# Four cross-attention layers, each followed by a routed or quantized feed-forward layer

A Trainium2 kernel in Tile, and a series of changes to it. Each change is traced through the code, then its result is given.

The 2048 tokens stay in SBUF as sixteen residual tiles `xs[i]` of 128 tokens, handled in `NB = 4` blocks, and every layer adds an attention to 77 context rows and then a feed-forward result in place. In the first and last feed-forward layer, `route` places the two expert picks of each token into 39 pieces of 128 slots: 15 tiles of two pieces and 9 tiles of one, whose rows are gathered and returned by indirect DMAs through DRAM. TensorE accumulates into four "mm" and two "mm2" PSUM slots, VectorE and ScalarE evacuate them, and large weights pass through three "wbig" slots. Loads, transposes, first products and the pending `rest` of the job before are interleaved in program order. Tile derives all waits and slot releases from the accesses.

## The kernel

This version passes the check below. Parts that the changes do not touch are left out, as marked.

~~~python
from contextlib import ExitStack
import concourse.bass as bass
import concourse.tile as tile
from concourse import bass_isa, mybir
from concourse._compat import with_exitstack
from concourse.masks import make_identity
F32 = mybir.dt.float32
BF16 = mybir.dt.bfloat16
I32 = mybir.dt.int32
U8 = mybir.dt.uint8
AF = mybir.ActivationFunctionType
ALU = mybir.AluOpType
AX = mybir.AxisListType
PSUM = bass.MemoryType.PSUM
DRAM = bass.MemoryType.DRAM
P = 128
D = 256
NT = 2048
NTI = 16
NB = 4
TB = 512
NK = 77
NK1 = NK + 1
NH = 16
DH = 16
NST = 8
NEG = -3.0e38
MAGIC = 12582912.0
LN_EPS = 1e-5
Q_EPS = 1e-8
WBIG = 4096
W3 = 768
W2 = 1152
NQ0, NF0, NH0 = 39, 15, 9
Y0 = 5120
COL = {"q0": 0, "k0": 1, "q1": 2, "k1": 3, "q2": 4, "qs2": 5, "k2": 6, "ks2": 7, "q3": 8, "k3": 9}
ROW = {"v0": 0, "o0": 1, "v1": 2, "v2": 3, "o2": 4, "v3": 5, "o3": 6}
MATS = (("q", "k", "v", "o"), ("q", "k", "v"), ("q", "qs", "k", "ks", "v", "o"), ("q", "k", "v", "o"))
# ... lines 39 to 42 left out
):
    nc = tc.nc
    V, S, G, T = nc.vector, nc.scalar, nc.gpsimd, nc.tensor
    const = ctx.enter_context(tc.tile_pool(name="const", bufs=1))
    xpool = ctx.enter_context(tc.tile_pool(name="xres", bufs=1))
    hpool = ctx.enter_context(tc.tile_pool(name="hT", bufs=1))
    wpool = ctx.enter_context(tc.tile_pool(name="wbig", bufs=3))
    apool = ctx.enter_context(tc.tile_pool(name="aw", bufs=1))
    lnp = ctx.enter_context(tc.tile_pool(name="ln", bufs=3))
    gp = ctx.enter_context(tc.tile_pool(name="gate", bufs=2))
    gs1 = ctx.enter_context(tc.tile_pool(name="gatestate", bufs=1))
    dram = ctx.enter_context(tc.tile_pool(name="dram", bufs=1, space=DRAM))
    psA = ctx.enter_context(tc.tile_pool(name="psA", bufs=4, space=PSUM))
    psB = ctx.enter_context(tc.tile_pool(name="psB", bufs=2, space=PSUM))
    def mm(name, dt=F32, cols=512):
        return psA.tile([P, cols], dt, tag="mm", name=name)
    def mm2(name):
        return psB.tile([P, 2, 512], F32, tag="mm2", name=name)
    xs = []
    def load_x(j):
        xb = xpool.tile([P, 4, D], F32, tag=f"x{j}", name=f"x{j}")
# ... lines 64 to 67 left out
    for b in range(2):
        ct = const.tile([NK, D], F32, tag=f"ctx{b}", name=f"ctx{b}")
# ... lines 70 to 72 left out
    def load_attn(l):
        n = len(MATS[l])
        w = apool.tile([P, 6, 2, D], F32, tag="aw", name=f"aw{l}")
# ... lines 76 to 79 left out
        r = apool.tile([P, 2, D], F32, tag="arow", name=f"arow{l}")
# ... lines 81 to 91 left out
    def prefetch(k):
        while len(big_tiles) <= min(k, len(big) - 1):
            n = len(big_tiles)
            w = wpool.tile([P, WBIG], F32, tag="wbig", name=f"wbig_{n}")
            nc.sync.dma_start(out=w[:, 0 : big[n].shape[1]], in_=big[n])
            big_tiles.append(w)
    def weights(k, to=len(big) - 1):
        prefetch(min(k + 2, to))
        return big_tiles[k]
# ... lines 101 to 103 left out
    cols = const.tile([P, len(COL), 2], F32, tag="cols", name="cols")
    nc.scalar.dma_start(out=cols.rearrange("p n c -> p (n c)"), in_=bcol)
    bc = const.tile([P, 24 + D], F32, tag="bc", name="bc")
    nc.scalar.dma_start(out=bc, in_=bcast.partition_broadcast(P))
    ident = const.tile([P, P], F32, tag="ident", name="ident")
    make_identity(nc, ident)
    ident16 = const.tile([P, P], BF16, tag="ident16", name="ident16")
    V.tensor_copy(ident16, ident)
    ones = const.tile([P, P], F32, tag="ones", name="ones")
    G.memset(ones, 1.0)
    nhalf = const.tile([P, NB], F32, tag="nhalf", name="nhalf")
    G.memset(nhalf, -0.5)
    headmask = const.tile([P, 8], F32, tag="headmask", name="headmask")
# ... lines 117 to 124 left out
    parity = const.tile([P, 2], F32, tag="parity", name="parity")
    for i in range(2):
        V.tensor_reduce(parity[:, i : i + 1], headmask[:, i::2], AX.X, ALU.add)
    def heads_of(nm, n, ap, axes):
        sel = const.tile([P, n], F32, tag=nm, name=nm)
# ... lines 130 to 135 left out
    pick4 = const.tile([P, 4, NK1], BF16, tag="pick4", name="pick4")
    G.memset(pick4[:, :, NK:NK1], 0.0)
    V.tensor_copy(pick4[:, :, 0:NK], hsel4.unsqueeze(2).to_broadcast([P, 4, NK]))
    ones2 = const.tile([NK1, 2, 2 * DH], F32, tag="ones2", name="ones2")
    G.memset(ones2, 0.0)
    last = const.tile([NK1, 1], F32, tag="last", name="last")
# ... lines 142 to 147 left out
    tg = const.tile([P, 8], F32, tag="tg", name="tg")
    S.activation(tg, bc[:, 16:24], AF.Tanh)
    ctxT = const.tile([P, 2, 2 * NK], F32, tag="ctxT", name="ctxT")
# ... lines 151 to 156 left out
    def tables():
        nonlocal gw, b13_sb, b2_sb, b1q_sb, ones16, earlier, earlier16, pick, iota_c, tokid, tile128, rev
        nonlocal iota_p, iota_r, iota_t0, place3, within, iota_2p, tile256
        scratch = tc.alloc_tile_pool(name="scratch", bufs=1)
        gw = const.tile([P, 2, 32], F32, tag="gw", name="gw")
        nc.scalar.dma_start(out=gw.rearrange("p n c -> p (n c)"), in_=gatew)
        b13_sb = const.tile([P, 9, 2, 2, 4], F32, tag="b13", name="b13_sb")
        nc.scalar.dma_start(out=b13_sb.rearrange("p e w a i -> p (e w a i)"), in_=b13)
        b2_sb = const.tile([9, D], F32, tag="b2", name="b2_sb")
        nc.scalar.dma_start(out=b2_sb, in_=b2all)
        b1q_sb = const.tile([P, 8], F32, tag="b1q", name="b1q_sb")
        nc.scalar.dma_start(out=b1q_sb, in_=b1q)
        ones16 = const.tile([P, P], BF16, tag="ones16", name="ones16")
        G.memset(ones16, 1.0)
        earlier = const.tile([P, P], F32, tag="earlier", name="earlier")
# ... lines 172 to 175 left out
        earlier16 = const.tile([P, P], BF16, tag="earlier16", name="earlier16")
        V.tensor_copy(earlier16, earlier)
        hsel = heads_of("hsel", NH, ident[:, NK : NK + 3 * NH].rearrange("p (s h) -> p h s", h=NH), AX.X)
        pick = const.tile([P, NH, NK1], BF16, tag="pick", name="pick")
# ... lines 180 to 184 left out
        def iota_f(name, shape, pattern, base, mult):
            ii = scratch.tile(shape, I32, tag=name + "_i", name=name + "_i")
            G.iota(ii, pattern=pattern, base=base, channel_multiplier=mult)
            ff = const.tile(shape, F32, tag=name, name=name)
# ... lines 189 to 196 left out
        def pairs_of(nm, nf, nh):
            it = const.tile([P, nf + nh], F32, tag=nm, name=nm)
# ... lines 199 to 204 left out
        within = const.tile([P, 16, NTI], F32, tag="within", name="within")
        G.memset(within, 1.0)
        G.memset(within[:, :, 0:1], 0.0)
        iota_2p = const.tile([P, 2], F32, tag="iota_2p", name="iota_2p")
        for k in range(2):
            V.tensor_scalar(iota_2p[:, k : k + 1], iota_p, 2.0, float(k), ALU.mult, ALU.add)
        tile256 = const.tile([P, NTI], F32, tag="tile256", name="tile256")
        V.tensor_scalar(tile256, tile128, 2.0, float(Y0), ALU.mult, ALU.add)
        for l, src, dt in ((2, mask2.bitcast(U8), U8), (3, mask3, I32)):
            raw = scratch.tile([P, NST, NK], dt, tag=f"mraw{l}", name=f"mraw{l}")
            nc.scalar.dma_start(out=raw, in_=src.rearrange("(s p k) -> p s k", p=P, k=NK))
            add = const.tile([P, NST, NK], BF16, tag=f"madd{l}", name=f"madd{l}")
# ... lines 217 to 220 left out
            left = const.tile([P, NST], F32, tag=f"left{l}", name=f"left{l}")
# ... lines 222 to 228 left out
    def layernorm(j, tagp, hT, each=None):
        mv = lnp.tile([P, NB, 2], F32, tag="mv", name=f"mv_{tagp}_{j}")
        for k in range(4):
            st = lnp.tile([P, 6], F32, tag="st", name=f"st_{tagp}_{j}_{k}")
            V.bn_stats(st, xs[4 * j + k])
            V.bn_aggr(mv[:, k, :], st)
        ve = lnp.tile([P, NB], F32, tag="ve", name=f"ve_{tagp}_{j}")
        V.tensor_scalar(ve, mv[:, :, 1], LN_EPS, None, ALU.add)
        rs = lnp.tile([P, NB], F32, tag="rs", name=f"rs_{tagp}_{j}")
        G.tensor_tensor(rs, ve, nhalf, ALU.pow)
        pts = [mm(f"hTp_{tagp}_{j}_{dc}") for dc in range(2)]
        for k in range(4):
            h = lnp.tile([P, D], F32, tag="h", name=f"h_{tagp}_{j}_{k}", bufs=4)
# ... lines 242 to 250 left out
    def new_hT(j, tagp):
        return hpool.tile([P, 2, TB], F32, tag=f"hT{j}", name=f"hT_{tagp}_{j}")
    def bcl(ap, n):
        return ap.unsqueeze(2).to_broadcast([ap.shape[0], ap.shape[1], n])
    def bcm(ap, n):
        return ap.unsqueeze(1).to_broadcast([ap.shape[0], n, ap.shape[1]])
    def first_max(vals, n, oh, nm, pool=gp):
        nb = vals.shape[1]
        m = pool.tile([P, nb], F32, tag=f"fm_m{nb}", name=f"fm_m_{nm}")
        V.tensor_reduce(m, vals, AX.X, ALU.max)
        s = pool.tile([P, nb, n], F32, tag=f"fm_s{nb}_{n}", name=f"fm_s_{nm}")
# ... lines 262 to 265 left out
    def two_max(vals, n, sel, nm, first=None, second=None, pool=gp):
        nb = vals.shape[1]
        a = pool.tile([P, nb, n], F32, tag=f"tm_a{nb}_{n}", name=f"tm_a_{nm}") if first is None else first
        first_max(vals, n, a, nm + "a", pool)
        rest = pool.tile([P, nb, n], F32, tag=f"tm_r{nb}_{n}", name=f"tm_r_{nm}")
        V.scalar_tensor_tensor(rest, a, NEG, vals, ALU.mult, ALU.add)
        oh = pool.tile([P, nb, n], F32, tag=f"tm_o{nb}_{n}", name=f"tm_o_{nm}") if second is None else second
        first_max(rest, n, oh, nm + "b", pool)
        V.tensor_tensor(sel, a, oh, ALU.add)
    def gate_logits(j, hT, off, n, nm, pl=None):
        pl = mm(f"lg_{nm}_{j}") if pl is None else pl
        for k in range(4):
            for dc in range(2):
                T.matmul(
                    pl[:, k * n : (k + 1) * n], lhsT=hT[:, dc, k * P : (k + 1) * P],
                    rhs=gw[:, dc, off : off + n], start=(dc == 0), stop=(dc == 1),
                )
        return pl[:, 0 : NB * n].rearrange("p (k n) -> p k n", n=n)
# ... lines 284 to 297 left out
    def value(l, w, b):
# ... lines 299 to 304 left out
        return pv
    def project(w, m, hT, ec, nm):
        pq = mm(nm)
        for dc in range(2):
# ... lines 309 to 313 left out
    def heads_attention(l, ahead=None, behind=None):
        scale = 1.0 if l == 2 else 1.0 / 4.0
        with ExitStack() as st:
            ap1 = st.enter_context(tc.tile_pool(name=f"at1_{l}", bufs=1))
            yield
            w = attn_w.pop(l)
            if l == 2:
                rk = ap1.tile([P, 2, NK], F32, tag="ropek", name="ropek_sb")
                nc.scalar.dma_start(out=rk, in_=rope.rearrange("p (a s) -> p a s", a=2)[:, :, 0:NK])
            kT = ap1.tile([P, 2, 2 * NK], F32, tag="kT", name=f"kT{l}")
            pk = keys(l, "k", w, "k")
            if l == 2:
                pks = keys(l, "ks", w, "ks")
                for ec in range(2):
                    for b in range(2):
# ... lines 329 to 332 left out
                        ks = ap1.tile([P, NK], F32, tag="ks", name=f"ks_{ec}_{b}")
# ... lines 334 to 340 left out
            kz = ap1.tile([P, 2, 2, 2, NK1], F32, tag="kz", name=f"kz{l}")
# ... lines 342 to 347 left out
            for b in range(2):
                kb = ap1.tile([P, 2, 8, NK], F32, tag=f"kbd{b}", name=f"kbd{l}_{b}")
# ... lines 350 to 354 left out
                va = ap1.tile([NK1, NH, 2 * DH], F32, tag=f"va{b}", name=f"va{l}_{b}")
# ... lines 356 to 366 left out
            madd = ap1.tile([P, NST, P], BF16, tag="madd", name=f"maddt{l}")
# ... lines 368 to 371 left out
            if l == 2:
                rp = wpool.tile([P, 2, NST * P], F32, tag="wbig", name="rope_sb")
                nc.scalar.dma_start(out=rp.rearrange("p a s -> p (a s)"), in_=rope)
            ap2 = st.enter_context(tc.tile_pool(name=f"at2_{l}", bufs=2))
            ap3 = st.enter_context(tc.tile_pool(name=f"at3_{l}", bufs=3))
            ap4 = st.enter_context(tc.tile_pool(name=f"at4_{l}", bufs=4))
# ... lines 378 to 385 left out
            def queries(j, ec):
                hT = hTs[j]
                if ec == 0:
                    qTs[j] = ap3.tile([P, 2, TB], F32, tag="qT", name=f"qT{l}_{j}")
                qT = qTs[j]
                pq = project(w, "q", hT, ec, f"q{l}_{j}_{ec}")
                if l == 2:
# ... lines 393 to 397 left out
                    qs = ap1.tile([P, TB], F32, tag="qs", name=f"qss_{j}_{ec}")
# ... lines 399 to 402 left out
            def maxima(j, k):
                i = 4 * j + k
                b, sq = i // NST, i % NST
                if k == 0:
                    nms[j] = ap2.tile([P, 4, 4, 2, 2], F32, tag="nm", name=f"nm{l}_{j}")
# ... lines 408 to 440 left out
            def turned(j):
                sq = (4 * j) % NST
                pm = mm(f"mT{l}_{j}", BF16, 1024)
                for k in range(4):
                    T.transpose(pm[:, k * P : (k + 1) * P], madd[:, sq + k, :], ident16)
                MTs[j] = ap2.tile([P, TB], BF16, tag="MT", name=f"MT{l}_{j}")
                S.copy(MTs[j], pm[:, 0:TB])
            def probabilities(j, ec, i):
# ... lines 449 to 465 left out
                pT = ap4.tile([NK1, 4, TB], F32, tag="pT", name=f"pT{l}_{j}_{ec}_{i}")
# ... lines 467 to 469 left out
            def combine(j, ec):
# ... lines 471 to 482 left out
                rz = ap1.tile([P, TB], F32, tag="rz", name=f"rz{l}_{j}_{ec}")
                V.reciprocal(rz, pz)
                if ec == 0:
                    atTs[j] = ap2.tile([P, 2, TB], F32, tag="atT", name=f"atT{l}_{j}")
                V.tensor_tensor(atTs[j][:, ec, :], pa, rz, ALU.mult)
            def finish(j):
                for k in range(4):
# ... lines 490 to 496 left out
                    V.scalar_tensor_tensor(xs[i], po[:, 0:D], tg[:, l : l + 1], xs[i], ALU.mult, ALU.add)
            def has(step, j, *rest):
                if 0 <= j < NB:
                    step(j, *rest)
# ... lines 501 to 535 left out
    def whole_attention(l, st):
        w = attn_w.pop(l)
        scale = 1.0 / 16.0
        ap1 = st.enter_context(tc.tile_pool(name=f"at1_{l}", bufs=1, side="right"))
        ap3 = st.enter_context(tc.tile_pool(name=f"at3_{l}", bufs=3, side="right"))
        kT = ap1.tile([P, 2, 2 * NK], F32, tag="kT", name=f"kT{l}")
# ... lines 542 to 545 left out
        for b in range(2):
            vb = ap1.tile([NK, D], F32, tag=f"v{b}", name=f"vs{l}_{b}")
# ... lines 548 to 554 left out
        def queries(j):
            qTs[j] = ap3.tile([P, 2, TB], F32, tag="qT", name=f"qT{l}_{j}")
# ... lines 557 to 559 left out
        def scores(j):
# ... lines 561 to 569 left out
            mx = ap3.tile([P, 4], F32, tag="mx", name=f"mx{l}_{j}")
            V.tensor_reduce(mx, sc, AX.X, ALU.max)
            pr = ap3.tile([P, 4, NK], F32, tag="pr", name=f"pr{l}_{j}", bufs=2)
            V.tensor_tensor(pr, sc, bcl(mx, NK), ALU.subtract)
            S.activation(pr, pr, AF.Exp, scale=scale)
            den = ap3.tile([P, 4], F32, tag="den", name=f"den{l}_{j}")
# ... lines 576 to 579 left out
        def turned(j):
            pp = mm(f"pp{l}_{j}")
            for k in range(4):
                T.transpose(pp[:NK, k * P : (k + 1) * P], prs[j][:, k, :], ident)
            prs[j] = ap3.tile([NK, TB], F32, tag="pT", name=f"pT{l}_{j}", bufs=2)
            S.copy(prs[j], pp[:NK, :])
# ... lines 586 to 594 left out
    def route(nm, pool, pool2, oh, nf, nh, per, low, high):
        nti = oh[0].shape[1]
        n8i = 8 * nti
        def small(tag, shape, dt=F32):
            return pool.tile(shape, dt, tag=f"r_{tag}", name=f"r_{tag}_{nm}")
# ... lines 600 to 624 left out
        over = small("over", [P, 1])
        V.tensor_scalar(over, uptop[:, 7:8], 2.0, -2.0 * nf, ALU.mult, ALU.add)
        V.tensor_scalar(over, over, 0.0, None, ALU.max)
        ends, oddat, diff = (small(t, [P, 8]) for t in ("ends", "oddat", "diff"))
        V.tensor_scalar(ends, pair, 2.0 * P, None, ALU.mult)
        V.tensor_tensor(oddat, uptoo, odd, ALU.subtract)
        V.tensor_scalar(oddat, oddat, over, 2.0 * nf, ALU.add, ALU.add)
        V.scalar_tensor_tensor(oddat, oddat, float(P), ends, ALU.mult, ALU.subtract)
# ... lines 633 to 671 left out
        for n in range(0, nn, per):
            grp = slice(n, n + per)
            k, i = n // nti, n % nti
            a = pool2.tile([P, per, P], BF16, tag="r_a", name=f"r_a_{nm}_{n}")
            V.tensor_tensor(a, bcm(iota_c, per), bcl(rr[:, grp], P), ALU.is_equal)
            b = pool2.tile([P, 2, per, nq], BF16, tag="r_b", name=f"r_b_{nm}_{n}")
# ... lines 678 to 680 left out
            for u in range(per):
# ... lines 682 to 684 left out
                )
        slotf = small("slotf", [P, nq])
        V.tensor_reduce(slotf, ps[:, 0 : 2 * nq].rearrange("p (s q) -> p q s", s=2), AX.X, ALU.add)
        return row, slotf, wrow
    def mixed(nf, nh):
        return sorted(range(nf + nh), key=lambda t: ((t + 0.5) / nf, 0) if t < nf else ((t - nf + 0.5) / nh, 1))
    NE, C, NF = 16, 128, 8
    h1_dram = dram.tile([NT, D], F32, tag="h_dram", name="h_dram")
    eo1_dram = dram.tile([NE * C, D], F32, tag="eo_dram", name="eo_dram")
    oh1 = gs1.tile([P, NTI, NE], BF16, tag="oh1", name="oh1")
    place1 = gs1.tile([P, NTI, 2, NE], BF16, tag="place1", name="place1")
    wgt1 = gs1.tile([P, NTI], F32, tag="wgt1", name="wgt1")
    row1 = gs1.tile([P, NTI], I32, tag="row1", name="row1")
# ... lines 698 to 703 left out
    def gate1(j):
        pl = gate_logits(j, hT1[j], 8, NE, "f1")
        lg = gp.tile([P, NB, NE], F32, tag="g1l", name=f"g1l_{j}")
# ... lines 707 to 711 left out
        m = gp.tile([P, NB], F32, tag="g1m", name=f"g1m_{j}")
# ... lines 713 to 718 left out
    def shared_first(n):
        wsh[n] = wpool.tile([P, 4096], F32, tag="wbig", name=f"w0s_{n}")
        nc.sync.dma_start(
            out=wsh[n], in_=wbig0[8 * P * 4096 : 9 * P * 4096].rearrange("(r f) -> r f", f=4096)
        )
    def ffn0(st1):
        h_dram = dram.tile([NT, D], F32, tag="h0_dram", name="h0_dram")
        eo_dram = dram.tile([NQ0 * P, D], F32, tag="eo0_dram", name="eo0_dram")
        with ExitStack() as st:
            f1 = st.enter_context(tc.tile_pool(name="f0a", bufs=1))
            f2 = st.enter_context(tc.tile_pool(name="f0b", bufs=2))
            f3 = st.enter_context(tc.tile_pool(name="f0c", bufs=3))
# ... lines 731 to 734 left out
            def shared_rest(n):
                w = f3.tile([P, W2], F32, tag="w02", name=f"w02s_{n}")
                nc.scalar.dma_start(out=w, in_=w2rows[rest0 + 8 * P : rest0 + 9 * P])
                wsh[n] = wsh[n], w
            shared_rest(0)
            hTs = []
            oh = [f1.tile([P, NTI, 8], F32, tag=f"oh{k}", name=f"oh0_{k}") for k in range(2)]
            wk = f1.tile([P, 2, NTI], F32, tag="wk", name="wk0")
            def keep(i, h):
                nc.sync.dma_start(out=h_dram[i * P : (i + 1) * P, :], in_=h)
            for j in range(NB):
# ... lines 746 to 750 left out
                m = gp.tile([P, NB], F32, tag="g0m", name=f"g0m_{j}")
                V.tensor_reduce(m, lg, AX.X, ALU.max)
                sc = gp.tile([P, NB, 8], F32, tag="g0s", name=f"g0s_{j}")
# ... lines 754 to 758 left out
                bi = gp.tile([P, NB, 8], F32, tag="g0b", name=f"g0b_{j}")
                V.tensor_tensor(bi, sc, bcm(bc[:, 0:8], NB), ALU.add)
                sel = gp.tile([P, NB, 8], F32, tag="g0sel", name=f"g0sel_{j}")
                two_max(bi, 8, sel, f"f0_{j}", oh[0][:, blk, :], oh[1][:, blk, :])
                comb = gp.tile([P, NB, 9], F32, tag="g0c", name=f"comb_{j}")
# ... lines 764 to 766 left out
                for k in range(2):
                    wt = gp.tile([P, NB, 8], F32, tag="g0w", name=f"g0w_{j}_{k}")
                    V.tensor_tensor(wt, comb[:, :, 0:8], oh[k][:, blk, :], ALU.mult)
                    V.tensor_reduce(wk[:, k, blk], wt, AX.X, ALU.add)
                for k in range(4):
                    pc = mm(f"cT_{j}_{k}")
                    T.transpose(pc[:9, 0:P], comb[:, k, :], ident)
                    cT = f2.tile([9, P], F32, tag="cT", name=f"cTs_{j}_{k}")
# ... lines 775 to 784 left out
            def hidden(w13, bias, rhs, n, hid, nm):
                per = TB // n
                for ic in range(4):
                    if ic % per == 0:
                        g = f2.tile([P, per, n], F32, tag="ug", name=f"ug{nm}_{ic}")
                        li = f2.tile([P, per, n], F32, tag="ul", name=f"ul{nm}_{ic}")
                    if per > 1:
                        pa = mm2(f"h{nm}_{ic}")
                        both = [pa[:, a, 0 : 2 * n].rearrange("p (w t) -> p w t", w=2) for a in range(2)]
                    else:
                        both = [mm2(f"h{nm}_{ic}_{a}") for a in range(2)]
                    for a, u in enumerate((g, li)):
                        for wi in range(2):
                            for dc in range(2):
                                T.matmul(
                                    both[a][:, wi, :], lhsT=w13[:, dc, wi, a, ic * P : (ic + 1) * P], rhs=rhs(dc),
                                    start=(dc == 0), stop=(dc == 1),
                                )
                        uu = u[:, ic % per, :]
                        S.activation(uu, both[a][:, 0, :], AF.Identity, bias=bias[:, 0, a, ic : ic + 1])
                        V.scalar_tensor_tensor(
                            uu, both[a][:, 1, :], bias[:, 1, a, ic : ic + 1], uu, ALU.add, ALU.mult
                        )
                    if ic % per == per - 1:
                        part = hid[:, ic - per + 1 : ic + 1, :]
                        V.tensor_scalar(g, g, 7.0, None, ALU.min)
                        S.activation(part, g, AF.Sigmoid, scale=1.702)
                        V.tensor_scalar(li, li, -7.0, 7.0, ALU.max, ALU.min)
                        V.tensor_tensor(g, g, part, ALU.mult)
                        V.scalar_tensor_tensor(part, li, 1.0, g, ALU.add, ALU.mult)
                    yield
            loaded, turned = {}, {}
            nt = NF0 + NH0
            order = mixed(NF0, NH0)
            def pieces(t):
                return range(2 * t, 2 * t + 2) if t < NF0 else range(NF0 + t, NF0 + t + 1)
            def load(t):
                def fetch(out, src, at):
                    G.indirect_dma_start(
                        out=out, out_offset=None, in_=src, in_offset=bass.IndirectOffsetOnAxis(ap=at, axis=0),
                    )
                xg = []
                for s, q in enumerate(pieces(t)):
                    x1 = f3.tile([P, D], F32, tag="xg0", name=f"xg0_{t}_{s}", bufs=4)
                    fetch(x1, h_dram, slot[:, q : q + 1])
                    xg.append(x1)
                w13 = wpool.tile([P, 4096], F32, tag="wbig", name=f"w0_{t}")
                fetch(w13, w13rows, wrow[:, t : t + 1])
                w2 = f3.tile([P, W2], F32, tag="w02", name=f"w02_{t}")
                fetch(w2, w2rows, wrow2[:, t : t + 1])
                loaded[t] = views(w13, w2), xg
            def turn(t):
                xgT = f2.tile([P, 2, 2 * P], F32, tag="xgT0", name=f"xgT0s_{t}")
                n = len(pieces(t)) * P
                px = mm(f"xgT0_{t}")
                pxv = px.rearrange("p (c t) -> p c t", c=2)
                for s in range(n // P):
                    for dc in range(2):
                        T.transpose(
                            pxv[:, dc, s * P : (s + 1) * P], loaded[t][1][s][:, dc * P : (dc + 1) * P], ident
                        )
                V.tensor_copy(xgT[:, :, 0:n], pxv[:, :, 0:n])
                turned[t] = xgT
            def shared(j):
                w13, w2, bias = views(*wsh[j // 2])
                hid = f2.tile([P, 4, TB], F32, tag="hid", name=f"hid_s_{j}")
                def rest():
                    for k in range(4):
                        i = 4 * j + k
                        po = mm(f"eo_s_{i}")
                        for ic in range(4):
                            T.matmul(
                                po[:, 0:D], lhsT=hid[:, ic, k * P : (k + 1) * P], rhs=w2[:, ic, :],
                                start=(ic == 0), stop=(ic == 3),
                            )
                        V.scalar_tensor_tensor(xs[i], po[:, 0:D], tg[:, 4:5], xs[i], ALU.mult, ALU.add)
                return hidden(w13, bias, lambda dc: hTs[j][:, dc, :], TB, hid, f"s_{j}"), rest
            def routed(t):
                (w13, w2, bias), _ = loaded[t]
                n = len(pieces(t)) * P
                hid = f2.tile([P, 4, 2 * P], F32, tag="hidr", name=f"hid_r_{t}")[:, :, 0:n]
                def rest():
                    po = mm(f"eo0_{t}")
                    eo = f2.tile([P, 2, D], F32, tag="eo0", name=f"eo0s_{t}")
                    for s, q in enumerate(pieces(t)):
                        for ic in range(4):
                            T.matmul(
                                po[:, s * D : (s + 1) * D], lhsT=hid[:, ic, s * P : (s + 1) * P], rhs=w2[:, ic, :],
                                start=(ic == 0), stop=(ic == 3),
                            )
                    S.copy(eo[:, 0 : n // P].rearrange("p s d -> p (s d)"), po[:, 0 : n // P * D])
                    q = pieces(t)[0]
                    nc.sync.dma_start(
                        out=eo_dram[q * P : q * P + n, :].rearrange("(s p) d -> p s d", p=P), in_=eo[:, 0 : n // P]
                    )
                return hidden(w13, bias, lambda dc: turned[t][:, dc, 0:n], n, hid, f"r_{t}"), rest
            row, slotf, wrow = route("f0", f1, f2, oh, NF0, NH0, 2, iota_p.to_broadcast([P, 2]), tile128)
            slot = f1.tile([P, NQ0], I32, tag="slot", name="slot0")
            V.tensor_copy(slot, slotf)
            wrow2 = f1.tile([P, nt], I32, tag="wrow2", name="wrow2")
            V.tensor_scalar(wrow2, wrow, rest0, None, ALU.add)
            jobs = [(shared, 0), (shared, 1)] + [(routed, t) for t in order]
            left = None
            for n, (job, arg) in enumerate(jobs):
                if n == 0:
                    load(order[0])
                    load(order[1])
                steps, rest = job(arg)
                for ic, _ in enumerate(steps):
                    if ic == 0 and left is not None:
                        left()
                    if ic == 1 and n + 1 < len(jobs) and jobs[n + 1][0] is routed:
                        turn(jobs[n + 1][1])
                left = rest
                if job is routed:
                    at = order.index(arg) + 2
                    if at < nt:
                        load(order[at])
                    elif at == nt:
                        shared_first(1)
                        shared_rest(1)
            def gathered(j):
                for i in range(4 * j, 4 * j + 4):
                    for k in range(2):
                        ga = lnp.tile([P, D], F32, tag="h", name=f"ga0_{i}_{k}", bufs=4)
                        G.indirect_dma_start(
                            out=ga, out_offset=None, in_=eo_dram,
                            in_offset=bass.IndirectOffsetOnAxis(ap=row[:, k * NTI + i : k * NTI + i + 1], axis=0),
                        )
                        V.scalar_tensor_tensor(xs[i], ga, wk[:, k, i : i + 1], xs[i], ALU.mult, ALU.add)
            s2, rest2 = shared(2)
            next(s2)
            left()
            prefetch(1)
            gathered(0)
# ... lines 920 to 961 left out
    def combine1(j):
        for i in range(4 * j, 4 * j + 4):
            ga = lnp.tile([P, D], F32, tag="h", name=f"ga_{i}", bufs=4)
# ... lines 965 to 969 left out
    def ffn1(meanwhile):
        with ExitStack() as st:
            f1 = st.enter_context(tc.tile_pool(name="f1a", bufs=1))
            f2 = st.enter_context(tc.tile_pool(name="f1c", bufs=2))
            f3 = st.enter_context(tc.tile_pool(name="f1b", bufs=3))
# ... lines 975 to 979 left out
            tot = f1.tile([P, NE, NTI], F32, tag="tot", name="tots")
            V.tensor_copy(tot, ptot[:, 0 : NTI * NE].rearrange("p (i e) -> p e i", e=NE))
            run = f1.tile([P, NE, NTI], F32, tag="run", name="run")
# ... lines 983 to 987 left out
            base = f1.tile([P, NTI, NE], F32, tag="base", name="base")
# ... lines 989 to 993 left out
            loc = f1.tile([P, NTI], F32, tag="loc", name="loc")
            V.tensor_reduce(loc, base, AX.X, ALU.add)
            at = f1.tile([P, NTI, C], BF16, tag="atc", name="atc")
# ... lines 997 to 1005 left out
            slotf = f1.tile([P, NE], F32, tag="slotf", name="slotf")
            V.tensor_reduce(slotf, pslot[:, 0 : 2 * NE].rearrange("p (s e) -> p e s", s=2), AX.X, ALU.add)
            slot = f1.tile([P, NE], I32, tag="slot", name="slot")
            V.tensor_copy(slot, slotf)
            xgs, xgTs, hs = {}, {}, {}
            def fetch(e):
                xgs[e] = f3.tile([P, D], F32, tag="xg", name=f"xg_{e}", bufs=4)
# ... lines 1013 to 1016 left out
            def turn(e):
                pt = mm(f"xgT_{e}")
                for dc in range(2):
                    T.transpose(pt[:, dc * P : (dc + 1) * P], xgs[e][:, dc * P : (dc + 1) * P], ident)
                xgTs[e] = f3.tile([P, 2, C], F32, tag="xgT", name=f"xgTs_{e}")
                V.tensor_copy(xgTs[e].rearrange("p c t -> p (c t)"), pt[:, 0 : 2 * C])
            def first(e):
# ... lines 1024 to 1032 left out
                hs[e] = f2.tile([P, 2, 512], F32, tag="hh", name=f"hh_{e}")
                S.activation(hs[e][:, 0, :], ph[:, 0, :], AF.Relu)
                V.tensor_scalar(hs[e][:, 1, :], ph[:, 1, :], 0.0, None, ALU.max)
            def second(e):
# ... lines 1037 to 1043 left out
                eo = f3.tile([P, D], F32, tag="eo", name=f"eos_{e}")
# ... lines 1045 to 1048 left out
            ok = f1.tile([P, NTI], F32, tag="ok", name="ok")
# ... lines 1050 to 1052 left out
            rowf = f1.tile([P, NTI], F32, tag="rowf", name="rowf")
# ... lines 1054 to 1071 left out
    def quant2():
        w2p, wt = q2["pool"], weights(big_at[2])
        tmp = tc.alloc_tile_pool(name="f2q", bufs=2)
        def quant_w(src, n, m, nm):
            mx = w2p.tile([P, n], F32, tag=f"wm{nm}", name=f"wm{nm}")
            V.tensor_reduce(mx, src, AX.X, ALU.max, apply_absolute_value=True)
            V.tensor_scalar(mx, mx, Q_EPS, None, ALU.max)
            sw = w2p.tile([P, n], F32, tag=f"sw{nm}", name=f"sw{nm}")
            V.tensor_scalar(sw, mx, 1.0 / 127.0, None, ALU.mult)
            V.reciprocal(mx, sw)
            qT = w2p.tile([P, m // P, n * P], BF16, tag=f"wq{nm}", name=f"wq{nm}")
            per = min(m, 512) // P
            for r in range(n):
                for c0 in range(0, m // P, per):
                    part = src[:, r, c0 * P : (c0 + per) * P]
                    t = tmp.tile([P, per * P], F32, tag="t", name=f"wt{nm}_{r}_{c0}")
                    V.tensor_scalar(t, part, mx[:, r : r + 1], MAGIC, ALU.mult, ALU.add)
                    q = tmp.tile([P, per * P], BF16, tag="q", name=f"wi{nm}_{r}_{c0}", bufs=4)
# ... lines 1090 to 1101 left out
        for c in range(2):
            dg = tmp.tile([P, P], F32, tag="dg", name=f"dg_{c}")
            V.tensor_scalar(dg, ident, sw2[:, c : c + 1], None, ALU.mult)
            T.matmul(ps2[:, c * P : (c + 1) * P], lhsT=ones, rhs=dg, start=True, stop=True)
        s2row = w2p.tile([P, D], F32, tag="s2row", name="s2row")
        V.tensor_copy(s2row, ps2[:, 0:D])
        q2["row"] = s2row
        q2["max"] = w2p.tile([P, NTI], F32, tag="rmax", name="rmax")
        tmp.release()
    def norm2(j):
        if j == 0:
            q2["h"] = wpool.tile([P, NTI, D], F32, tag="wbig", name="h2")
        h2, blk = q2["h"], slice(4 * j, 4 * j + 4)
        mv = lnp.tile([P, NB, 2], F32, tag="mv", name=f"mv_f2_{j}")
        for k in range(4):
            st = lnp.tile([P, 6], F32, tag="st", name=f"st_f2_{j}_{k}")
            V.bn_stats(st, xs[4 * j + k])
            V.bn_aggr(mv[:, k, :], st)
        ve = lnp.tile([P, NB], F32, tag="ve", name=f"ve_f2_{j}")
        V.tensor_scalar(ve, mv[:, :, 1], LN_EPS, None, ALU.add)
        rs = lnp.tile([P, NB], F32, tag="rs", name=f"rs_f2_{j}")
# ... lines 1123 to 1128 left out
    def ffn2(meanwhile):
        with ExitStack() as st:
            f1 = st.enter_context(tc.tile_pool(name="f2a", bufs=1))
            f2 = st.enter_context(tc.tile_pool(name="f2b", bufs=2))
            w1q, w2q = q2["w1"], q2["w2"]
            def quant_scale(mx, nm):
                al = f1.tile([P, 1], F32, tag=f"al{nm}", name=f"al{nm}")
                G.partition_all_reduce(al, mx, P, bass_isa.ReduceOp.max)
                V.tensor_scalar(al, al, Q_EPS, 1.0 / 255.0, ALU.max, ALU.mult)
                inv = f1.tile([P, 1], F32, tag=f"inv{nm}", name=f"inv{nm}")
                V.reciprocal(inv, al)
                return al, inv
            mx = f1.tile([P, 1], F32, tag="mx1", name="mx1")
            V.tensor_reduce(mx, q2["max"], AX.X, ALU.max)
            s_in, inv = quant_scale(mx, "1")
            b2 = f1.tile([P, D], F32, tag="b2", name="b2q")
# ... lines 1145 to 1159 left out
            for p in range(2):
                xq = f1.tile([P, 2, 2, TB], BF16, tag=f"xq{p}", name=f"xq_{p}")
                for u in range(2):
                    t = f2.tile([P, 2, TB], F32, tag="t", name=f"xt_{p}_{u}")
# ... lines 1164 to 1166 left out
                if p == 0:
                    sc1 = f1.tile([P, 8], F32, tag="sc1", name="sc1")
                    V.tensor_scalar(sc1, q2["s1"], s_in, None, ALU.mult)
                    bq1 = f1.tile([P, 8], F32, tag="bq1", name="bq1")
# ... lines 1171 to 1174 left out
            hmax = f1.tile([P, 2, 8], F32, tag="hmax", name="hmax")
            hs = {}
            for p in range(2):
                for fc in range(8):
                    if fc % 4 == 0:
                        hs[p, fc // 4] = (
                            f1.tile([P, 4, 2 * TB], F32, tag="h2", name=f"h2_{p}_{fc // 4}") if (p, fc) == (1, 0)
                            else wpool.tile([P, 4, 2 * TB], F32, tag="wbig", name=f"h2_{p}_{fc // 4}")
# ... lines 1183 to 1197 left out
            def integers(n):
                p, at = n // 4, n % 4 * 2 * P
                hq = f2.tile([P, 8, 2 * P], BF16, tag="q", name=f"hq_{n}")
                for g in range(2):
                    t = f2.tile([P, 4, 2 * P], F32, tag="t", name=f"ht_{n}_{g}")
# ... lines 1203 to 1205 left out
            less = f1.tile([P, 1], F32, tag="less", name="less")
            G.memset(less, -MAGIC)
            hqs = {0: integers(0)}
            sc2 = f1.tile([P, D], F32, tag="sc2", name="sc2")
            V.tensor_scalar(sc2, q2["row"], s_h, None, ALU.mult)
            bq2 = f1.tile([P, D], F32, tag="bq2", name="bq2")
# ... lines 1212 to 1215 left out
            for n in range(NTI // 2):
# ... lines 1217 to 1226 left out
                y = f2.tile([P, 2, D], F32, tag="y", name=f"y2_{n}")
# ... lines 1228 to 1232 left out
    h3_dram = dram.tile([NT, D], F32, tag="h3_dram", name="h3_dram")
    y3_dram = dram.tile([Y0 + 2 * NT, D], F32, tag="y3_dram", name="y3_dram")
    rows3 = []
    def norm3(j):
        if not rows3:
            rows3.append(wpool.tile([P, NTI, D], F32, tag="wbig", name="h3"))
            rows3.append(wpool.tile([P, WBIG], F32, tag="wbig", name="w3sh"))
# ... lines 1240 to 1244 left out
        mv = lnp.tile([P, NB, 2], F32, tag="mv", name=f"mv_f3_{j}")
        for k in range(4):
            st = lnp.tile([P, 6], F32, tag="st", name=f"st_f3_{j}_{k}")
            V.bn_stats(st, xs[4 * j + k])
            V.bn_aggr(mv[:, k, :], st)
        ve = lnp.tile([P, NB], F32, tag="ve", name=f"ve_f3_{j}")
        V.tensor_scalar(ve, mv[:, :, 1], LN_EPS, None, ALU.add)
        rs = lnp.tile([P, NB], F32, tag="rs", name=f"rs_f3_{j}")
# ... lines 1253 to 1260 left out
    def ffn3():
        h3, wsh = rows3
        nt = NF0 + NH0
        order = mixed(NF0, NH0)
        w3rows = wbig3[0:8].rearrange("e p f -> (e p) f")
        with ExitStack() as st:
            f1 = st.enter_context(tc.tile_pool(name="f3a", bufs=1))
            f2 = st.enter_context(tc.tile_pool(name="f3b", bufs=2))
            f3 = st.enter_context(tc.tile_pool(name="f3c", bufs=3))
            fx = st.enter_context(tc.tile_pool(name="f3d", bufs=8))
            hTs = {}
            def turned(j):
                hT = new_hT(j, "f3")
                pts = [mm(f"hTp_f3_{j}_{dc}") for dc in range(2)]
                for k in range(4):
                    for dc in range(2):
                        T.transpose(
                            pts[dc][:, k * P : (k + 1) * P], h3[:, 4 * j + k, dc * P : (dc + 1) * P], ident
                        )
                V.tensor_copy(hT[:, 0, :], pts[0])
                S.copy(hT[:, 1, :], pts[1])
                hTs[j] = hT
                for dc in range(2):
                    T.matmul(
                        pl[32 * j : 32 * j + 32, :], lhsT=gw[:, dc, :], rhs=hT[:, dc, :],
                        start=(dc == 0), stop=(dc == 1),
                    )
            def gate():
                lgs = f3.tile([P, TB], F32, tag="sg", name="lgs3", bufs=4)
                V.tensor_copy(lgs[:, 0:256], pl[:, 0:256])
                S.copy(lgs[:, 256:512], pl[:, 256:512])
                pt = mm("lgT_f3")
                for k in range(4):
                    T.transpose(pt[:, k * P : (k + 1) * P], lgs[:, k * P : (k + 1) * P], ident)
                sf = f1.tile([P, NTI, 8], F32, tag="g3s", name="g3s")
                S.activation(
                    sf.rearrange("p (j k) n -> p j k n", k=4),
                    pt.rearrange("p (k j n) -> p j k n", k=4, j=4)[:, :, :, 24:32], AF.Sigmoid,
                )
                V.tensor_tensor(sf, sf, bcm(bc[:, 8:16], NTI), ALU.add)
                gs = f1.tile([P, NTI, 4], F32, tag="g3g", name="g3g")
                V.tensor_tensor(gs, sf[:, :, 0::2], sf[:, :, 1::2], ALU.add)
                gsel = f1.tile([P, NTI, 4], F32, tag="g3gs", name="g3gs")
                two_max(gs, 4, gsel, "f3g", pool=f1)
                tm = f1.tile([P, NTI, 8], F32, tag="g3t", name="g3t")
                V.tensor_tensor(
                    tm.rearrange("p k (g e) -> p k g e", e=2), sf.rearrange("p k (g e) -> p k g e", e=2),
                    gsel.unsqueeze(3).to_broadcast([P, NTI, 4, 2]), ALU.mult,
                )
                sel = f1.tile([P, NTI, 8], F32, tag="g3sel", name="g3sel")
                oh = [f1.tile([P, NTI, 8], F32, tag=f"oh{k}", name=f"oh3_{k}") for k in range(2)]
                two_max(tm, 8, sel, "f3", oh[0], oh[1], pool=f1)
                return sf, sel, oh
            def weigh(sf, sel, oh):
                V.tensor_tensor(sel, sel, sf, ALU.mult)
                den = f1.tile([P, NTI], F32, tag="g3d", name="g3d")
# ... lines 1317 to 1321 left out
                wk = f1.tile([P, 2, NTI], F32, tag="wk", name="wk3")
                for k in range(2):
                    wt = f1.tile([P, NTI, 8], F32, tag="g3w", name=f"g3w_{k}")
# ... lines 1325 to 1327 left out
            def pieces(t):
                return range(2 * t, 2 * t + 2) if t < NF0 else range(NF0 + t, NF0 + t + 1)
# ... lines 1330 to 1333 left out
            def activated(pa, n, nm):
                sg = f3.tile([P, TB], F32, tag="sg", name=f"sg3_{nm}", bufs=4)[:, 0:n]
# ... lines 1336 to 1339 left out
            def hidden(w, rhs, n, nm):
                pa = mm2(f"gu{nm}")
                for s in range(2):
                    for dc in range(2):
                        T.matmul(pa[:, s, 0:n], lhsT=w[:, s, dc, :], rhs=rhs(dc), start=(dc == 0), stop=(dc == 1))
                return activated(pa, n, nm)
            def shared(j):
                both = [views(wsh[:, u * W3 : (u + 1) * W3]) for u in range(2)]
                sgs = [hidden(w, lambda dc: hTs[j][:, dc, :], TB, f"s{j}_{u}") for u, (w, _) in enumerate(both)]
                def rest():
                    for k in range(4):
                        i = 4 * j + k
                        po = mm(f"o3_{i}")
                        for u in range(2):
                            T.matmul(
                                po[:, 0:D], lhsT=sgs[u][:, k * P : (k + 1) * P], rhs=both[u][1],
                                start=(u == 0), stop=(u == 1),
                            )
                        V.scalar_tensor_tensor(xs[i], po[:, 0:D], tg[:, 7:8], xs[i], ALU.mult, ALU.add)
                return rest
            loaded, xTs = {}, {}
            def fetch(out, src, at):
                G.indirect_dma_start(
                    out=out, out_offset=None, in_=src, in_offset=bass.IndirectOffsetOnAxis(ap=at, axis=0),
                )
            def load(t):
                xg = []
                for q in pieces(t):
                    x1 = fx.tile([P, D], F32, tag="xg", name=f"xg3_{q}", bufs=12)
                    fetch(x1, h3_dram, slot[:, q : q + 1])
                    xg.append(x1)
                w = fx.tile([P, W3], F32, tag="w3", name=f"w3_{t}")
                at = nc.sync.value_load(wrow[0:1, t : t + 1])
                nc.sync.dma_start(out=w, in_=w3rows[bass.ds(at, P), :])
                loaded[t] = views(w), xg
            def turn(t):
                n = len(pieces(t)) * P
                xT = f3.tile([P, 2, 2 * P], F32, tag="xT", name=f"xT3s_{t}")
                px = mm(f"xT3_{t}")
                pxv = px.rearrange("p (c t) -> p c t", c=2)
                for s in range(n // P):
                    for dc in range(2):
                        T.transpose(
                            pxv[:, dc, s * P : (s + 1) * P], loaded[t][1][s][:, dc * P : (dc + 1) * P], ident
                        )
                S.copy(xT[:, :, 0:n], pxv[:, :, 0:n])
                xTs[t] = xT
            def routed(t):
                (w, wd), _ = loaded[t]
                n = len(pieces(t)) * P
                sg = hidden(w, lambda dc: xTs[t][:, dc, 0:n], n, f"r{t}")
                def rest():
                    po = mm(f"eo3_{t}")
                    for s in range(n // P):
                        T.matmul(
                            po[:, s * D : (s + 1) * D], lhsT=sg[:, s * P : (s + 1) * P], rhs=wd, start=True, stop=True
                        )
                    eo = f3.tile([P, 2, D], F32, tag="eo", name=f"eo3s_{t}", bufs=4)
                    S.copy(eo[:, 0 : n // P].rearrange("p s d -> p (s d)"), po[:, 0 : n // P * D])
                    for s, q in enumerate(pieces(t)):
                        put = G.indirect_dma_start(
                            out=y3_dram, out_offset=bass.IndirectOffsetOnAxis(ap=dest[:, q : q + 1], axis=0),
                            in_=eo[:, s, :], in_offset=None,
                        )
                        tc.declare_no_dep(put.ins, group="y3", reason="rows of their own")
                        tc.add_to_no_dep_group("y3", put.ins)
                return rest
            pl = mm("lg_f3")
            for j in range(NB):
                turned(j)
            picked = gate()
            row, slotf, wrow = route("f3", f1, f2, picked[2], NF0, NH0, 4, iota_2p, tile256)
            tok = f1.tile([P, NQ0], F32, tag="tok", name="tok3")
            V.tensor_scalar(tok, slotf, -float(Y0), 0.0, ALU.add, ALU.max)
            V.tensor_scalar(tok, tok, 0.5, -0.25, ALU.mult, ALU.add)
            slot = f1.tile([P, NQ0], I32, tag="slot", name="slot3")
            V.tensor_scalar(tok, tok, MAGIC, None, ALU.add)
            V.tensor_scalar(slot, tok, MAGIC, None, ALU.subtract)
            free = f1.tile([P, NQ0], F32, tag="free", name="free3")
            V.tensor_scalar(free, slotf, 0.0, None, ALU.is_equal)
            V.tensor_tensor(free, free, place3, ALU.mult)
            dest = f1.tile([P, NQ0], I32, tag="dest", name="dest3")
            V.tensor_tensor(dest, slotf, free, ALU.add)
            AHEAD = 5
            late = []
            def push(rest):
                late.append(rest)
                if len(late) > 1:
                    late.pop(0)()
# ... lines 1429 to 1434 left out
            for n, t in enumerate(order):
                push(routed(t))
                if n + 1 < nt:
                    turn(order[n + 1])
                if n + AHEAD < nt:
                    load(order[n + AHEAD])
            push(shared(3))
            late.pop(0)()
            for j in range(NB):
                y = f2.tile([P, 4, 2, D], F32, tag="y", name=f"y3_{j}")
# ... lines 1445 to 1448 left out
                for k4 in range(4):
                    i = 4 * j + k4
                    for k in range(2):
                        V.scalar_tensor_tensor(xs[i], y[:, k4, k], wk[:, k, i : i + 1], xs[i], ALU.mult, ALU.add)
    def whole(steps):
        for _ in steps:
            pass
# ... lines 1456 to 1459 left out
    q2["pool"] = tc.alloc_tile_pool(name="w2p", bufs=1, side="right")
# ... lines 1461 to 1475 left out
def _layout(inputs):
# ... lines 1477 to 1513 left out
    out["rope"] = np.concatenate([np.tile(own, (8, 1)), np.tile(other, (8, 1))], 1)
# ... lines 1515 to 1548 left out
    out["b1q"] = a["L2_ffn_b1"].reshape(8, P).T
    def units(w, shared):
        u = np.concatenate([w, shared.reshape(D, 2, P).transpose(1, 0, 2)])
        return u.reshape(10, 2, P, P).transpose(0, 2, 1, 3).reshape(10, P, -1)
# ... lines 1553 to 1562 left out
_ARGS = [
# ... lines 1564 to 1566 left out
def kernel(**inputs):
# ... lines 1568 to 1572 left out
    for name in _ARGS:
        v = laid[name]
        arrays[f"in_{name}_dram"] = v
        args.append(nc.dram_tensor(f"in_{name}_dram", v.shape, mybir.dt.from_np(v.dtype), kind="ExternalInput").ap())
    args.append(nc.dram_tensor("out_0_dram", (NT, D), F32, kind="ExternalOutput").ap())
# ... lines 1578 to 1582 left out
~~~

## The check

Each version is built for the chip and then run in the instruction-level simulator with its race detector on. The run must end, and the outputs must be finite and agree with the reference within bounds. A version can fail by a data race (a PSUM bank conflict among them), a semaphore race, a deadlock, NaN or inf, wrong values, a read of memory that it has not written, or a refusal by the build. The simulator fills memory that was never written with NaN and refuses most reads of bytes that still belong to an earlier tile. Tile gives a tile its slot at its first write; tiles of one tag take their slots in the order in which the code first writes them, while other ready work may be reordered; a deadlock over slots is found when the kernel is built.

## Change 1, to the kernel above

~~~diff
--- before.py
+++ after.py
@@ -32,6 +32,7 @@
 W3 = 768
 W2 = 1152
 NQ0, NF0, NH0 = 39, 15, 9
+NO0 = 5
 Y0 = 5120
 COL = {"q0": 0, "k0": 1, "q1": 2, "k1": 3, "q2": 4, "qs2": 5, "k2": 6, "ks2": 7, "q3": 8, "k3": 9}
 ROW = {"v0": 0, "o0": 1, "v1": 2, "v2": 3, "o2": 4, "v3": 5, "o3": 6}
@@ -625,6 +626,8 @@
         over = small("over", [P, 1])
         V.tensor_scalar(over, uptop[:, 7:8], 2.0, -2.0 * nf, ALU.mult, ALU.add)
         V.tensor_scalar(over, over, 0.0, None, ALU.max)
+        ones_used = small("used", [P, 1], I32)
+        V.tensor_tensor(ones_used, uptoo[:, 7:8], over, ALU.add)
         ends, oddat, diff = (small(t, [P, 8]) for t in ("ends", "oddat", "diff"))
         V.tensor_scalar(ends, pair, 2.0 * P, None, ALU.mult)
         V.tensor_tensor(oddat, uptoo, odd, ALU.subtract)
@@ -685,7 +688,7 @@
                 )
         slotf = small("slotf", [P, nq])
         V.tensor_reduce(slotf, ps[:, 0 : 2 * nq].rearrange("p (s q) -> p q s", s=2), AX.X, ALU.add)
-        return row, slotf, wrow
+        return row, slotf, wrow, ones_used
     def mixed(nf, nh):
         return sorted(range(nf + nh), key=lambda t: ((t + 0.5) / nf, 0) if t < nf else ((t - nf + 0.5) / nh, 1))
     NE, C, NF = 16, 128, 8
@@ -815,7 +818,7 @@
                     yield
             loaded, turned = {}, {}
             nt = NF0 + NH0
-            order = mixed(NF0, NH0)
+            order = mixed(NF0, NO0)
             def pieces(t):
                 return range(2 * t, 2 * t + 2) if t < NF0 else range(NF0 + t, NF0 + t + 1)
             def load(t):
@@ -878,31 +881,42 @@
                         out=eo_dram[q * P : q * P + n, :].rearrange("(s p) d -> p s d", p=P), in_=eo[:, 0 : n // P]
                     )
                 return hidden(w13, bias, lambda dc: turned[t][:, dc, 0:n], n, hid, f"r_{t}"), rest
-            row, slotf, wrow = route("f0", f1, f2, oh, NF0, NH0, 2, iota_p.to_broadcast([P, 2]), tile128)
+            row, slotf, wrow, used0 = route("f0", f1, f2, oh, NF0, NH0, 2, iota_p.to_broadcast([P, 2]), tile128)
             slot = f1.tile([P, NQ0], I32, tag="slot", name="slot0")
             V.tensor_copy(slot, slotf)
             wrow2 = f1.tile([P, nt], I32, tag="wrow2", name="wrow2")
             V.tensor_scalar(wrow2, wrow, rest0, None, ALU.add)
-            jobs = [(shared, 0), (shared, 1)] + [(routed, t) for t in order]
-            left = None
-            for n, (job, arg) in enumerate(jobs):
-                if n == 0:
-                    load(order[0])
-                    load(order[1])
-                steps, rest = job(arg)
-                for ic, _ in enumerate(steps):
-                    if ic == 0 and left is not None:
-                        left()
-                    if ic == 1 and n + 1 < len(jobs) and jobs[n + 1][0] is routed:
-                        turn(jobs[n + 1][1])
-                left = rest
-                if job is routed:
-                    at = order.index(arg) + 2
-                    if at < nt:
-                        load(order[at])
-                    elif at == nt:
-                        shared_first(1)
-                        shared_rest(1)
+            def chain(jobs, order, behind=None):
+                left = None
+                for n, (job, arg) in enumerate(jobs):
+                    if n == 0:
+                        for t in order[:2]:
+                            load(t)
+                        if job is routed:
+                            turn(arg)
+                    steps, rest = job(arg)
+                    for ic, _ in enumerate(steps):
+                        if ic == 0 and left is not None:
+                            left()
+                        if ic == 1 and n + 1 < len(jobs) and jobs[n + 1][0] is routed:
+                            turn(jobs[n + 1][1])
+                    left = rest
+                    if job is routed:
+                        at = order.index(arg) + 2
+                        if at < len(order):
+                            load(order[at])
+                        elif at == len(order) and behind is not None:
+                            behind()
+                return left
+            def second_load():
+                shared_first(1)
+                shared_rest(1)
+            zero = f1.tile([P, D], F32, tag="zero", name="zero0")
+            G.memset(zero, 0.0)
+            for q in range(2 * NF0 + NO0, NQ0):
+                nc.scalar.dma_start(out=eo_dram[q * P : (q + 1) * P, :], in_=zero)
+            count = nc.values_load(used0[0:1, 0:1], min_val=0, max_val=NH0)
+            left = chain([(shared, 0), (shared, 1)] + [(routed, t) for t in order], order, second_load)
             def gathered(j):
                 for i in range(4 * j, 4 * j + 4):
                     for k in range(2):
@@ -915,6 +929,10 @@
             s2, rest2 = shared(2)
             next(s2)
             left()
+            rare = range(NF0 + NO0, nt)
+            for u in range(0, nt - NF0 - NO0, 2):
+                with tc.If(count > NO0 + u):
+                    chain([(routed, t) for t in rare[u : u + 2]], rare[u : u + 2])()
             prefetch(1)
             gathered(0)
             gathered(1)
@@ -1408,7 +1426,7 @@
             for j in range(NB):
                 turned(j)
             picked = gate()
-            row, slotf, wrow = route("f3", f1, f2, picked[2], NF0, NH0, 4, iota_2p, tile256)
+            row, slotf, wrow, _ = route("f3", f1, f2, picked[2], NF0, NH0, 4, iota_2p, tile256)
             tok = f1.tile([P, NQ0], F32, tag="tok", name="tok3")
             V.tensor_scalar(tok, slotf, -float(Y0), 0.0, ALU.add, ALU.max)
             V.tensor_scalar(tok, tok, 0.5, -0.25, ALU.mult, ALU.add)
~~~

In `ffn0` only five single-piece tiles now always run; the other four run in pairs under `tc.If` on a count from `route`, and their `eo_dram` rows are zeroed first. Two things are to be checked: whether `ones_used` counts every single-piece tile that `row` can name, and whether the "wbig" and "w02" slots suffice inside each `tc.If` while `wsh[1]` is held.

`oddat` is `uptoo` less `odd`, plus `over`, plus `2.0 * nf`. An expert's odd piece thus stands behind 30 pair pieces, behind the `over` pieces of pairs beyond 15, and behind the odd pieces of lower experts. Column 7 of the running sum is the total, so the single pieces in use are the first `uptoo[7] + over` from piece 30, which is what `ones_used` holds. `pieces(t)` gives piece 15 + t for a single tile. Tiles 15 to 19 always write pieces 30 to 34, `count > 5` admits tiles 20 and 21, and `count > 7` admits 22 and 23. Every piece that `row` names is computed.

"wbig" and "w02" have three slots each. `next(s2)` has done one of four steps of `shared(2)`, so `wsh[1]` holds one of each. Inside a block `chain` loads its two tiles at `n == 0`. After the first job `at` is 2, equal to `len(order)`, and `behind` is None, so no third load follows. Two and one fill three slots. The last `rest` runs inside the block through the trailing `()`.

Verdict: it passes the check.

Result: the version passed the check.

## Change 2, on top of change 1

~~~diff
--- before.py
+++ after.py
@@ -911,10 +911,6 @@
             def second_load():
                 shared_first(1)
                 shared_rest(1)
-            zero = f1.tile([P, D], F32, tag="zero", name="zero0")
-            G.memset(zero, 0.0)
-            for q in range(2 * NF0 + NO0, NQ0):
-                nc.scalar.dma_start(out=eo_dram[q * P : (q + 1) * P, :], in_=zero)
             count = nc.values_load(used0[0:1, 0:1], min_val=0, max_val=NH0)
             left = chain([(shared, 0), (shared, 1)] + [(routed, t) for t in order], order, second_load)
             def gathered(j):
~~~

The zero fill of the `eo_dram` rows belonging to the conditional tiles is removed, so only a taken `tc.If` writes those rows. Two things are to be checked: whether `row` names no `eo_dram` row of a tile whose `tc.If` is not taken, and whether the gathers in `gathered` touch only the rows that `row` names, although `in_` is the whole of `eo_dram`.

Single pieces are filled from piece 30 upward without gaps: `oddat` adds `over` and `2.0 * nf` to the count of odd pieces before it, and the `over` pieces of surplus pairs come first. The highest piece that can hold a token is therefore 29 + `count`. If `count` is 5 or less, that is at most piece 34, the single piece of tile 19, which always runs. With 6 or 7 it is at most 36, and `count > 5` has run tiles 20 and 21. With 8 or 9 it is at most 38, and `count > 7` has run 22 and 23. A skipped tile owns no named row, and a tile that runs stores all 128 rows of its piece, empty slots included.

In `gathered` each DMA has `in_offset=bass.IndirectOffsetOnAxis(ap=row[:, k * NTI + i : k * NTI + i + 1], axis=0)`. That is one index per partition, so 128 rows are fetched, each chosen by `row`. The whole `eo_dram` as `in_` is the table that the indices address and widens only the dependency. The rows of skipped tiles stay unwritten and are never fetched.

Verdict: it passes the check.

Result: the version passed the check.

## Change 3, on top of change 1

This one passes the check and is taken as given; some later changes start from it.

~~~diff
--- before.py
+++ after.py
@@ -890,8 +890,8 @@
                 left = None
                 for n, (job, arg) in enumerate(jobs):
                     if n == 0:
-                        for t in order[:2]:
-                            load(t)
+                        load(order[0])
+                        load(order[1])
                         if job is routed:
                             turn(arg)
                     steps, rest = job(arg)
~~~

## Change 4, to the kernel above

~~~diff
--- before.py
+++ after.py
@@ -883,7 +883,7 @@
             V.tensor_copy(slot, slotf)
             wrow2 = f1.tile([P, nt], I32, tag="wrow2", name="wrow2")
             V.tensor_scalar(wrow2, wrow, rest0, None, ALU.add)
-            jobs = [(shared, 0), (shared, 1)] + [(routed, t) for t in order]
+            jobs = [(shared, 0), (shared, 1)] + [(routed, t) for t in order] + [(shared, 2), (shared, 3)]
             left = None
             for n, (job, arg) in enumerate(jobs):
                 if n == 0:
~~~

The job list in `ffn0` gains `(shared, 2)` and `(shared, 3)` after the routed tiles, while the code behind the loop that calls `shared(2)` is unchanged. Two things are to be checked: whether each `xs[i]` of the last two blocks receives the shared expert's output exactly once, and whether `wsh[1]` is loaded before, and keeps its slots through, every job that reads it.

The `rest` of `shared(j)` ends in `V.scalar_tensor_tensor(xs[i], po[:, 0:D], tg[:, 4:5], xs[i], ALU.mult, ALU.add)`, an addition in place for i from 4j to 4j + 3. In the version it starts from, the list's only shared jobs are 0 and 1, so blocks 2 and 3 can get theirs only behind the loop, where `s2, rest2 = shared(2)` begins.

With the longer list, the `rest` of `(shared, 2)` runs as `left()` in step 0 of `(shared, 3)`. The `rest` of `(shared, 3)` stays in `left` at the end of the loop and runs at the `left()` after `next(s2)`. By then `xs[8]` to `xs[15]` already hold the whole shared output. The unchanged code then goes on with `s2` and adds blocks 2 and 3 again.

The weights are in order: `shared_first(1)` and `shared_rest(1)` run at `at == nt`, after the last routed tile but one, ahead of `views(*wsh[1])`, and Tile keeps both slots until their last reader. Tile also orders the repeated additions, so nothing stops the build or races. The second batch entry simply carries the gated shared expert twice.

Verdict: it gives wrong values.

Result: the version gave wrong values.

~~~text
output 0 (2, 1024, 256): relative error 1.227e-01 (under 2e-2 is asked for); farthest at (1, 629, 125): -46.013877868652344 for -12.223786354064941
~~~

## Change 5, on top of change 3

~~~diff
--- before.py
+++ after.py
@@ -911,10 +911,6 @@
             def second_load():
                 shared_first(1)
                 shared_rest(1)
-            zero = f1.tile([P, D], F32, tag="zero", name="zero0")
-            G.memset(zero, 0.0)
-            for q in range(2 * NF0 + NO0, NQ0):
-                nc.scalar.dma_start(out=eo_dram[q * P : (q + 1) * P, :], in_=zero)
             count = nc.values_load(used0[0:1, 0:1], min_val=0, max_val=NH0)
             left = chain([(shared, 0), (shared, 1)] + [(routed, t) for t in order], order, second_load)
             def gathered(j):
~~~

The `zero` tile and the DMAs that cleared the `eo_dram` rows of the conditional tiles are deleted. Two things are to be checked: whether every `eo_dram` row fetched in `gathered` has been written by a tile that ran, and whether `count`, taken from `used0`, opens the `tc.If` of each tile that holds a token.

The order now has 20 tiles: the 15 wide ones store pieces 0 to 29 and tiles 15 to 19 store pieces 30 to 34, all without a condition. The last of these stores comes from `left()` behind `next(s2)`. Tiles 20 to 23 store pieces 35 to 38, each from a `rest` that runs inside its own block. `gathered(0)` stands behind both blocks and reads `eo_dram`, so Tile makes its gathers wait for these stores. A gather fetches only the 128 rows indexed by one column of `row`, and each store covers whole pieces, so a row is unwritten only if its tile was skipped.

`used0` is `uptoo[:, 7:8]` plus `over`, two small whole numbers that the I32 tile holds exactly. `oddat` places odd pieces at 30 + `over` + the odd pieces before, and surplus pair pieces fill the `over` places in front. Occupied single pieces are thus 30 to 29 + `count`. Piece 35 or 36 holds a token only if `count` is at least 6, which opens `count > 5`. Piece 37 or 38 needs at least 8, which opens `count > 7`. Each skipped tile is empty.

Verdict: it passes the check.

Result: the version passed the check.

## Change 6, on top of change 2

~~~diff
--- before.py
+++ after.py
@@ -926,9 +926,8 @@
             next(s2)
             left()
             rare = range(NF0 + NO0, nt)
-            for u in range(0, nt - NF0 - NO0, 2):
-                with tc.If(count > NO0 + u):
-                    chain([(routed, t) for t in rare[u : u + 2]], rare[u : u + 2])()
+            with tc.If(count > NO0):
+                chain([(routed, t) for t in rare[:3]], rare[:3])()
             prefetch(1)
             gathered(0)
             gathered(1)
~~~

The two conditional blocks, each running a pair of rare tiles, become one block that runs the first three when `count > NO0`. Two things are to be checked: whether the tiles run cover every `eo_dram` row that `row` can name, up to a `count` of `NH0`, and whether the third `load` inside the block can obtain "wbig" and "w02" slots while `wsh[1]` is held.

`rare` is `range(20, 24)`, so `rare[:3]` runs tiles 20, 21 and 22, pieces 35 to 37. A `count` of 9 fills piece 38 of tile 23, which now never runs, and the version it starts from has no zero fill behind it. That is a fault of values. The build, which comes first, meets the slots.

`chain` loads tiles 20 and 21 at `n == 0`. After the first job `at` is 2, below `len(order)` = 3, so `load(order[2])` follows. The body thus uses three "wbig" slots of a pool with `bufs=3`. A `tc.If` is scheduled as one unit, so it needs all three free before it can start. One is held by `w0s_1`, the weights of `wsh[1]`: `next(s2)` ran only the first of four steps of `shared(2)`.

The later steps that would release it stand behind the block. Each writes new "ug" and "ul" tiles, and those of the block come first in tag order. The block waits for the third slot, `w0s_1` waits for the later steps, and these wait for the block.

Verdict: it deadlocks.

Result: the version deadlocked.

~~~text
DeadlockException: Deadlock detected!
Tile arow2_5354 (needed by I-5355, InstDMACopy from kernel.py::85) is waiting for a slot of tag 'arow' of pool 'aw' (bufs=1); all of that tag's slots are held by arow1_1196.
Tile aw2_5352 (needed by I-5353, InstDMACopy from kernel.py::77) is waiting for a slot of tag 'aw' of pool 'aw' (bufs=1); all of that tag's slots are held by aw1_1194.
Tile w0_20_4108 (needed by I-4103, BassTileConditionalBlock from kernel.py::929) is waiting for a slot of tag 'wbig' of pool 'wbig' (bufs=3); only 1 of that tag's slots is held (by w0s_1_3990), but this control-flow block can't start until as many are free as its body uses.
If the tiles on a line above must be live at the same time, raise bufs= for their tag or give some of them another tag.
  line 1591, in kernel: with tile.TileContext(nc) as tc:
~~~

## Change 7, on top of change 3

~~~diff
--- before.py
+++ after.py
@@ -32,7 +32,7 @@
 W3 = 768
 W2 = 1152
 NQ0, NF0, NH0 = 39, 15, 9
-NO0 = 5
+NO0, NO3 = 5, 6
 Y0 = 5120
 COL = {"q0": 0, "k0": 1, "q1": 2, "k1": 3, "q2": 4, "qs2": 5, "k2": 6, "ks2": 7, "q3": 8, "k3": 9}
 ROW = {"v0": 0, "o0": 1, "v1": 2, "v2": 3, "o2": 4, "v3": 5, "o3": 6}
@@ -689,6 +689,10 @@
         slotf = small("slotf", [P, nq])
         V.tensor_reduce(slotf, ps[:, 0 : 2 * nq].rearrange("p (s q) -> p q s", s=2), AX.X, ALU.add)
         return row, slotf, wrow, ones_used
+    def tiles_used(count):
+        return nc.values_load(
+            count[0:1, 0:1], min_val=0, max_val=NH0, skip_runtime_bounds_check_because="it counts NH0 tiles"
+        )
     def mixed(nf, nh):
         return sorted(range(nf + nh), key=lambda t: ((t + 0.5) / nf, 0) if t < nf else ((t - nf + 0.5) / nh, 1))
     NE, C, NF = 16, 128, 8
@@ -901,6 +905,8 @@
                         if ic == 1 and n + 1 < len(jobs) and jobs[n + 1][0] is routed:
                             turn(jobs[n + 1][1])
                     left = rest
+                    if n == 10:
+                        count.append(tiles_used(used0))
                     if job is routed:
                         at = order.index(arg) + 2
                         if at < len(order):
@@ -911,11 +917,11 @@
             def second_load():
                 shared_first(1)
                 shared_rest(1)
+            count = []
             zero = f1.tile([P, D], F32, tag="zero", name="zero0")
             G.memset(zero, 0.0)
             for q in range(2 * NF0 + NO0, NQ0):
                 nc.scalar.dma_start(out=eo_dram[q * P : (q + 1) * P, :], in_=zero)
-            count = nc.values_load(used0[0:1, 0:1], min_val=0, max_val=NH0)
             left = chain([(shared, 0), (shared, 1)] + [(routed, t) for t in order], order, second_load)
             def gathered(j):
                 for i in range(4 * j, 4 * j + 4):
@@ -930,8 +936,8 @@
             next(s2)
             left()
             rare = range(NF0 + NO0, nt)
-            for u in range(0, nt - NF0 - NO0, 2):
-                with tc.If(count > NO0 + u):
+            for u in range(0, len(rare), 2):
+                with tc.If(count[0] > NO0 + u):
                     chain([(routed, t) for t in rare[u : u + 2]], rare[u : u + 2])()
             prefetch(1)
             gathered(0)
@@ -1279,7 +1285,7 @@
     def ffn3():
         h3, wsh = rows3
         nt = NF0 + NH0
-        order = mixed(NF0, NH0)
+        order = mixed(NF0, NO3)
         w3rows = wbig3[0:8].rearrange("e p f -> (e p) f")
         with ExitStack() as st:
             f1 = st.enter_context(tc.tile_pool(name="f3a", bufs=1))
@@ -1426,7 +1432,7 @@
             for j in range(NB):
                 turned(j)
             picked = gate()
-            row, slotf, wrow, _ = route("f3", f1, f2, picked[2], NF0, NH0, 4, iota_2p, tile256)
+            row, slotf, wrow, used3 = route("f3", f1, f2, picked[2], NF0, NH0, 4, iota_2p, tile256)
             tok = f1.tile([P, NQ0], F32, tag="tok", name="tok3")
             V.tensor_scalar(tok, slotf, -float(Y0), 0.0, ALU.add, ALU.max)
             V.tensor_scalar(tok, tok, 0.5, -0.25, ALU.mult, ALU.add)
@@ -1452,11 +1458,22 @@
             turn(order[0])
             for n, t in enumerate(order):
                 push(routed(t))
-                if n + 1 < nt:
+                if n + 1 < len(order):
                     turn(order[n + 1])
-                if n + AHEAD < nt:
+                if n + AHEAD < len(order):
                     load(order[n + AHEAD])
+                if n == 8:
+                    count = tiles_used(used3)
             push(shared(3))
+            rare = range(NF0 + NO3, nt)
+            for u in range(0, len(rare), 2):
+                with tc.If(count > NO3 + u):
+                    part = rare[u : u + 2]
+                    for t in part:
+                        load(t)
+                        turn(t)
+                    for rest in [routed(t) for t in part]:
+                        rest()
             late.pop(0)()
             for j in range(NB):
                 y = f2.tile([P, 4, 2, D], F32, tag="y", name=f"y3_{j}")
~~~

The `ffn0` count is read later, without a runtime bounds check, and `ffn3` likewise moves its last three single-piece tiles under `tc.If`. Two things are to be checked: whether "sg" slots suffice inside those blocks while `shared(3)`'s `rest` is pending, and whether every `y3_dram` row read into `y` is written by a tile that ran, with its "y3" scatter finished.

"sg" has `bufs=4`. `shared(3)` calls `hidden` twice and its `rest` keeps both tiles until `late.pop(0)()`, which now stands behind the blocks. `push(shared(3))` has already popped the `rest` of the last ordered tile, so that one's "sg" is free. The first block has `part` = 21, 22 and takes two through `routed`: two and two make four. The second takes one, for tile 23. Its neighbours fit as well: two "w3" of eight, two "xT" of three, two "eo" of four.

`mixed(NF0, NO3)` always runs pieces 0 to 35. `oddat` packs single pieces from 30, so `used3` ends them at 29 + `count`. `count > 6` runs pieces 36 and 37, and `count > 8` runs 38. `iota_2p` and `tile256` give each pick the row `Y0` + 2·token + k, and `dest` sends its slot there, so every such row has a tile that ran.

Group "y3" lifts the order only among the scatters entered as `put.ins`. The loop over `y` stands behind both blocks, and its reads wait for them. In `ffn0`, `n == 10` occurs only in the 22-job chain, before `count[0]` is used.

Verdict: it passes the check.

Result: the version passed the check.
